# A change to a kernel

A Trainium2 kernel in raw Bass. Each change is traced through the code before it is run; then its result is given, and at the end why.

## The inputs

From the reference program:

~~~python
kernel_name = 'mk_gnn_resnorm_d2_gnn_r8_44e15b'
~~~

The reference program's inputs, by name, type and shape:

~~~text
x: float32 [6250, 128]
src: int32 [100000]
dst: int32 [100000]
edge_type_8: int32 [100000]
L0_gnn_bases: float32 [3, 4, 128, 128]
L0_gnn_comp: float32 [3, 8, 4]
L0_gnn_root: float32 [3, 128, 128]
L0_gnn_bias: float32 [3, 128]
L0_gnn_bn_weight: float32 [2, 128]
L0_gnn_bn_bias: float32 [2, 128]
L1_gnn_W_in: float32 [128, 64]
L1_gnn_b_in: float32 [64]
L1_gnn_W_out: float32 [64, 128]
L1_gnn_b_out: float32 [128]
~~~

## The kernel

This version passes the check below. Parts that the changes do not touch are left out, as marked.

~~~python
from contextlib import ExitStack
import numpy as np
import concourse.bass as bass
from concourse import mybir
ALU = mybir.AluOpType
ACT = mybir.ActivationFunctionType
F32 = mybir.dt.float32
F16 = mybir.dt.float16
BF16 = mybir.dt.bfloat16
I32 = mybir.dt.int32
N, E, D, H = 6250, 100000, 128, 64
R, BASES, LAYERS, HOPS = 8, 4, 3, 3
EPS = 1e-5
BW = 512
NB = -(-N // BW)
NP = NB * BW
NBLK = -(-N // 128)
NROW = NBLK * 128
LAST = N - (NBLK - 1) * 128
EP, EC = 125, 800
assert EP * EC == E
B = 16
Q = B // 2
NG = E // 256 + NB
NT = 2 * NG
NIT = -(-NT // B)
LAST_B = NT - B * (NIT - 1)
CH = 4
NCH = B // CH
LAST_CH = -(-LAST_B // CH)
NCHUNK = NCH * (NIT - 1) + LAST_CH
NTP = CH * NCHUNK
WB = 4
HI = BW // 128
TH = R * HI
DC = 6
DCOLS = DC * NIT * LAYERS
SB = 8
PB = 4
GROUP = 2 * 128
NODST = 1048576.0
NPAIR = R // 2
CROW = 2 * NBLK
CU = 16
CU2 = CU // 2
BY_ACT = 5
SU = 16
SH = SU // 2
EMPTY = 2048
RUNB = -(-NT // 128)
NSI = EC // SU
CUTS = (36, 43, NSI)
PAIR = 2048
# ... lines 54 to 56 left out
def fills(words):
    parts, at = [], 0
    while at < words:
        p = 128 if words - at >= 256 else (words - at) // 2
        per = min(EMPTY, (words - at) // p // 2 * 2)
        parts.append((at, p, per))
        at += p * per
    return parts
def build(nc, x, src, dst, etype, bases, comp, root, bias, bn_w, bn_b, w_in, b_in, w_out, b_out, out):
    with ExitStack() as ctx:
        def sb(name, shape, dt=F32):
            return ctx.enter_context(nc.sbuf_tensor(name, shape, dt))
        def sem(name):
            return ctx.enter_context(nc.semaphore(name))
        def dram(name, shape, dt=F32):
            return nc.dram_tensor(name, shape, dt).ap()
# ... lines 73 to 77 left out
        inv_sqrt_dram = dram("inv_sqrt", (NROW,))
        xT = sb("xT", [128, NP])
        agg = sb("agg", [128, NP])
        cur = sb("cur", [128, NP])
        bufD = sb("bufD", [128, NP])
        bufE = sb("bufE", [128, NP])
        sel = sb("sel", [128, SB, BW])
        msg = sb("msg", [128, B, D])
        slots = sb("slots", [128, NTP, 2])
# ... lines 87 to 95 left out
        bases_sb = sb("bases_sb", [128, BASES, D])
        comp_sb = sb("comp_sb", [128, LAYERS * R * BASES])
        root_sb = sb("root_sb", [128, LAYERS, D])
        bias_sb = sb("bias_sb", [128, LAYERS])
        bn_sb = sb("bn_sb", [128, 2, LAYERS - 1])
        w_in_sb = sb("w_in_sb", [128, 2 * H])
        w_out_sb = sb("w_out_sb", [2 * H, D])
        b_in_sb = sb("b_in_sb", [2 * H, 1])
        b_out_sb = sb("b_out_sb", [128, 1])
        iota = sb("iota", [128, BW])
        iota_types = sb("iota_types", [128, 3 * TH])
        iota16 = sb("iota16", [128, R * NBLK], F16)
        iota_group = sb("iota_group", [128, NTP // 2])
        ident = sb("ident", [128, 128])
        ident16 = sb("ident16", [128, 128], BF16)
        ones = sb("ones", [128, 128])
        mean_w = sb("mean_w", [128, 128])
        earlier = sb("earlier", [128, 128])
        zeros16 = sb("zeros16", [128, BW], F16)
        eps = sb("eps", [128, 1])
        stage_idx = sb("stage_idx", [128, B], I32)
        stage_addr = sb("stage_addr", [EP, SU], I32)
        stage_pay = sb("stage_pay", [EP, SU, 2])
        hist = sb("hist", [EP, NB + 1])
        small = sb("small", [128, 8, 16])
        small_i = sb("small_i", [128, 2, 16], I32)
        group_f = sb("group_f", [128, NTP // 2])
        stats = sb("stats", [128, NB, 6])
        moments = sb("moments", [128, 2])
        affine = sb("affine", [128, 4])
        def part(buf, at, cols, rows=EP, dt=F32):
            v = buf[0:rows, at:at + cols]
            return v if dt is F32 else v.bitcast(dt)
        src_i = part(bufD, 0, EC, dt=I32)
        dst_i = part(bufD, EC, EC, dt=I32)
        type_i = part(bufD, 2 * EC, EC, dt=I32)
        bucket_i = part(bufD, 3 * EC, EC, dt=I32)
        block_i = part(bufD, 4 * EC, EC, dt=I32)
        type_block = part(bufD, 5 * EC, EC)
        dst_low = part(bufD, 6 * EC, EC)
        bucket_f = part(bufD, 7 * EC, EC)
        inv_f = part(bufD, 0, R * NBLK, rows=128)
        rest_f = part(bufD, 512, 512, rows=CROW)
        inv_parts = part(bufD, 1024, 768, rows=CROW, dt=BF16).rearrange("p (a n) -> p a n", a=3)
        src_block = part(bufD, 4 * EC, DCOLS)
        src_low = part(bufD, 4 * EC + DCOLS, DCOLS)
        AT = 4 * EC + 2 * DCOLS
        DHOT = NBLK + 1 + 128
        degree_hot = part(bufD, AT, DC * DHOT // 2, dt=F16).rearrange("p (u n) -> p u n", u=DC)
        AT += DC * DHOT // 2
        deg_f = part(bufD, AT, 128, rows=NBLK)
        deg_r = part(bufD, AT + 128, 128, rows=NBLK)
        deg_out = part(bufD, AT + 256, 128, rows=NBLK)
        late_runs = bufD[:, 0:RUNB * 256].rearrange("p (j e w) -> p j e w", j=RUNB, w=2)
        in_bucket = part(bufE, 0, EC)
        running = part(bufE, EC, EC)
        position = part(bufE, 2 * EC, EC)
        term = part(bufE, 3 * EC, EC)
        HOT = R * NBLK + 128
        hot = part(bufE, 0, CU * HOT // 2, dt=F16).rearrange("p (u n) -> p u n", u=CU)
        away = part(bufE, CU * HOT // 2, CU * 64, dt=F16).rearrange("p (u n) -> p u n", u=CU)
        inv_count = bufE[0:3 * TH, 0:NB * 64].bitcast(BF16)
        inv_count_from = bufE[0:3 * TH, 0:PAIR // 2 + 64].bitcast(BF16)
        AT = NB * 64
# ... lines 160 to 170 left out
        rows = cur[:, 0:NROW].rearrange("p (b d) -> p b d", d=D)
        staging = sel[:, :, :].rearrange("p s n -> p (s n)")
        table_stage = staging.rearrange("p (s n) -> p s n", s=4)
        hop_stage = staging.rearrange("p (s n) -> p s n", s=8)
        empty = staging[:, 0:EMPTY].rearrange("p (t w) -> p t w", w=2)
        runs = msg[:, :, :].rearrange("p b d -> p (b d)")[:, 0:RUNB * 256].rearrange("p (j e w) -> p j e w", j=RUNB, w=2)
        psum = ctx.enter_context(nc.psum_tensor("psum", [128, 8, 512], F32))
# ... lines 178 to 180 left out
        empty_set, empty_out = sem("empty_set"), sem("empty_out")
        x_turned, x_kept = sem("x_turned"), sem("x_kept")
        hist_ready, base_ready = sem("hist_ready"), sem("base_ready")
        places_ready = sem("places_ready")
        placing = {k: sem(f"placing_{k}") for k in ("dst", "src")}
        rows_ready, rows_out = sem("rows_ready"), sem("rows_out")
        plan_ready, moved = sem("plan_ready"), sem("moved")
        dst_rank, rank_step = sem("dst_rank"), sem("rank_step")
        dst_placed, runs_in, runs_turned = sem("dst_placed"), sem("runs_in"), sem("runs_turned")
        degree_ready, degrees = sem("degree_ready"), sem("degrees")
        hot_ready, counted = sem("hot_ready"), sem("counted")
        keys_ready, away_ready, low_ready = sem("keys_ready"), sem("away_ready"), sem("low_ready")
        inv_found, inv_turned = sem("inv_found"), sem("inv_turned")
        inv_ready, inv_out, deg_ready, root_ready = sem("inv_ready"), sem("inv_out"), sem("deg_ready"), sem("root_ready")
        deg_done, deg_out_s, inv_clear, inv_in = sem("deg_done"), sem("deg_out_s"), sem("inv_clear"), sem("inv_in")
        scale_clear, scale_in = sem("scale_clear"), sem("scale_in")
        written = {k: [sem(f"written_{k}{h}") for h in range(2)] for k in ("dst", "src")}
        slots_ready = sem("slots_ready")
        weights_ready = sem("weights_ready")
        table_mm, table_act, table_dve = sem("table_mm"), sem("table_act"), sem("table_dve")
        table_out = [sem(f"table_out{s}") for s in range(4)]
        tables_used = sem("tables_used")
        root_mm, root_kept = sem("root_mm"), sem("root_kept")
        staged = sem("staged")
        gathered = [sem(f"gathered{b}") for b in range(B)]
        sel_ready, summed, added = sem("sel_ready"), sem("summed"), sem("added")
        hot_types, types_turned, types_kept, weight_rows, norms = sem("hot_types"), sem("types_turned"), sem("types_kept"), sem("weight_rows"), sem("norms")
        var_ready, std_ready, affine_ready, act_layer = sem("var_ready"), sem("std_ready"), sem("affine_ready"), sem("act_layer")
        ln_in, ln_mean, ln_centred, ln_square = sem("ln_in"), sem("ln_mean"), sem("ln_centred"), sem("ln_square")
        ln_var, ln_std, ln_out = sem("ln_var"), sem("ln_std"), sem("ln_out")
        squares_used, first_kept = sem("squares_used"), sem("first_kept")
        proj_mm, proj_kept, hop_scaled = sem("proj_mm"), sem("proj_kept"), sem("hop_scaled")
        hop_turned, hop_kept = sem("hop_turned"), sem("hop_kept")
        hop_out = [sem(f"hop_out{s}") for s in range(8)]
        agg_clear = sem("agg_clear")
        out_mm, out_biased = sem("out_mm"), sem("out_biased")
        out_turned, out_kept = sem("out_turned"), sem("out_kept")
        stored = sem("stored")
        passed = sem("passed")
        chunk = [slice(c * BW, (c + 1) * BW) for c in range(NB)]
        live = [slice(c * BW, min((c + 1) * BW, N)) for c in range(NB)]
        NXT = -(-NBLK // 4)
        HB = 7
        assert NBLK % HB == 0
        NHB = NBLK // HB
        CONVS = LAYERS + HOPS
        CONSTANTS = 14
        EMPTIES = ((edge_rows[E:2 * E, :], 2 * E), (placed["src"], 256 * NT), (placed["dst"], 2 * (128 * NT + E)))
        EMPTY_OUT = 16 * sum(len(fills(words)) for _, words in EMPTIES)
        PARAMS = 8 + LAYERS + 2 * (LAYERS - 1)
        blocks_of = [range(4 * m, min(4 * m + 4, NBLK)) for m in range(NXT)]
        def tiles(k, i, b=0):
            return NT * k + B * i + b
        def groups_of(k, i, q=0):
            return NG * k + Q * i + q
        def chunks(k, i, c=0):
            return NCHUNK * k + NCH * i + c
        def gathers(k, i, b):
            return 16 * ((NIT if b < LAST_B else NIT - 1) * k + i + 1)
        def turn_loop(engine, turn):
            with engine.Fori(0, NIT - 1) as i:
                turn(i, B)
            turn(NIT - 1, LAST_B)
        def apart(engine):
            engine.sem_inc(passed, 1)
        block = ctx.enter_context(nc.Block())
        @block.sync
        def _(sp):
            sp.dma_start(bases_sb[:, :, :], bases[0].rearrange("b i o -> i b o")).then_inc(bases_in, 16)
            sp.dma_start(comp_sb[:, :], comp.rearrange("(a l) r b -> a (l r b)", a=1).to_broadcast([128, LAYERS * R * BASES])).then_inc(bases_in, 16)
            sp.dma_start(dst_i, dst.rearrange("(p c) -> p c", p=EP)).then_inc(edges_in, 16)
            sp.dma_start(type_i, etype.rearrange("(p c) -> p c", p=EP)).then_inc(edges_in, 16)
# ... lines 253 to 263 left out
            for layer in range(LAYERS):
                sp.dma_start(bias_sb[:, layer:layer + 1], bias[layer].rearrange("(o a) -> o a", a=1)).then_inc(params_in, 16)
            for layer in range(LAYERS - 1):
                sp.dma_start(bn_sb[:, 0, layer:layer + 1], bn_w[layer].rearrange("(o a) -> o a", a=1)).then_inc(params_in, 16)
                sp.dma_start(bn_sb[:, 1, layer:layer + 1], bn_b[layer].rearrange("(o a) -> o a", a=1)).then_inc(params_in, 16)
            for half in range(2):
                here = slice(half * H, (half + 1) * H)
                sp.dma_start(w_in_sb[:, here], w_in).then_inc(params_in, 16)
                sp.dma_start(w_out_sb[here, :], w_out).then_inc(params_in, 16)
                sp.dma_start(b_in_sb[here, :], b_in.rearrange("(p a) -> p a", a=1)).then_inc(params_in, 16)
            sp.dma_start(b_out_sb[:, :], b_out.rearrange("(p a) -> p a", a=1)).then_inc(params_in, 16)
            def table(layer):
                for nb in range(NBLK):
                    n = NBLK * layer + nb
                    sp.wait_ge(table_act, n + 1)
                    if layer:
                        sp.wait_ge(table_dve, NBLK * (layer - 1) + nb + 1)
                    sp.dma_start(msg_table[nb * 128 * R:(nb + 1) * 128 * R, :].rearrange("(p r) d -> p (r d)", r=R),
                                 table_stage[:, n % 4, :]).then_inc(table_out[n % 4], 16)
            def load_runs(k, runs):
                for j in range(RUNB):
                    p = min(128, NT - j * 128)
                    sp.dma_start(runs[0:p, j, :, :].rearrange("p e w -> p (e w)"),
                                 placed[k][j * 128 * 128:(j * 128 + p) * 128, :].rearrange("(p e) w -> p (e w)", p=p)).then_inc(runs_in, 16)
# ... lines 288 to 308 left out
            for h in range(HI):
                sp.dma_start(inv_count[h:3 * TH:HI, 0:full * 128].rearrange("p (b n) -> p b n", n=128),
                             by_type[:, 0:full * BW].rearrange("a (b n) -> a b n", n=BW)[:, :, h * 128:(h + 1) * 128]).then_inc(inv_in, 16)
            sp.dma_start(inv_count[0:3 * TH:HI, full * 128:(full + 1) * 128], by_type[:, full * BW:NROW]).then_inc(inv_in, 16)
            for layer in range(1, LAYERS):
                sp.wait_ge(weights_ready, layer)
# ... lines 315 to 323 left out
            def load_scale():
                sp.dma_start(bufE[0:H, 0:NROW], inv_sqrt_dram.rearrange("(a n) -> a n", a=1).to_broadcast([H, NROW])).then_inc(scale_in, 16)
            load_scale()
            for hop in range(HOPS):
# ... lines 328 to 346 left out
        def _(pool):
            g = nc.gpsimd
            g.memset(empty[:, :, 0], 0.0).then_inc(empty_set, 1)
            g.memset(empty[:, :, 1], NODST).then_inc(empty_set, 1)
            g.memset(ones[:, :], 1.0).then_inc(constants, 1)
            g.memset(ident[:, :], 0.0).then_inc(constants, 1)
            g.memset(ident16[:, :], 0.0).then_inc(constants, 1)
            g.memset(zeros16[:, :], 0.0).then_inc(constants, 1)
            g.memset(eps[:, :], EPS).then_inc(constants, 1)
            g.memset(mean_w[:, :], 1.0 / D).then_inc(constants, 1)
            g.iota(iota[:, :], [[1, BW]], base=0, channel_multiplier=0, allow_small_or_imprecise_dtypes=True).then_inc(constants, 1)
            g.iota(iota16[:, :], [[1, R * NBLK]], base=0, channel_multiplier=0, allow_small_or_imprecise_dtypes=True).then_inc(constants, 1)
            g.iota(iota_group[:, :], [[1, NTP // 2]], base=0, channel_multiplier=0, allow_small_or_imprecise_dtypes=True).then_inc(constants, 1)
            g.iota(iota_types[:, :], [[0, 3], [1, TH]], base=0, channel_multiplier=0, allow_small_or_imprecise_dtypes=True).then_inc(constants, 1)
            pool.wait_ge(constants, 10)
            for m in (ident, ident16):
# ... lines 363 to 367 left out
            def place(k, first, last):
                def turn(i, peeled=False):
                    for h in range(2):
                        if not peeled:
                            pool.wait_ge(written[k][h], 16 * SH * i)
                        here = slice(h * SH, (h + 1) * SH)
                        g.tensor_copy(stage_addr[:, here], address[k][:, bass.ds(SU * i + h * SH, SH)]).then_inc(placing[k], 1)
                        g.tensor_copy(stage_pay[:, here, :], payload[k][:, bass.ds(SU * i + h * SH, SH), :]).then_inc(placing[k], 1)
                        pool.wait_ge(placing[k], 4 * i + 2 * h + 2)
                        apart(pool)
                        for c in range(h * SH, (h + 1) * SH):
                            g.indirect_dma_start(out=placed[k][0:128 * NT, :], out_offset=bass.IndirectOffsetOnAxis(ap=stage_addr[:, c:c + 1], axis=0),
                                                 in_=stage_pay[:, c, :], in_offset=None).then_inc(written[k][h], 16)
# ... lines 381 to 385 left out
            def gather(k):
                table, width = (msg_table, D) if k < LAYERS else (hop_table, H)
                def turn(i, n):
                    for b in range(n):
                        if b % CH == 0:
                            pool.wait_ge(staged, chunks(k, i, b // CH) + 1)
                        pool.wait_ge(summed, tiles(k, i, b) + 1)
                        apart(pool)
                        g.indirect_dma_start(out=msg[:, b, 0:width], out_offset=None, in_=table,
                                             in_offset=bass.IndirectOffsetOnAxis(ap=stage_idx[:, b:b + 1], axis=0)).then_inc(gathered[b], 16)
                turn_loop(pool, turn)
            def squares(n):
                for c in range(NB):
                    at = NB * n + c
                    pool.wait_ge(ln_centred, at + 1)
                    if c >= 4:
                        pool.wait_ge(ln_var, at - 3)
                    g.tensor_tensor(sel[:, c % 4, :], agg[:, chunk[c]], agg[:, chunk[c]], ALU.mult).then_inc(ln_square, 1)
            pool.wait_ge(empty_out, EMPTY_OUT)
            pool.wait_ge(places_ready, 1)
# ... lines 406 to 428 left out
        def _(act):
            a = nc.scalar
            def stage(i, c):
                a.copy(stage_idx[:, c * CH:(c + 1) * CH], slots[:, bass.ds(B * i + c * CH, CH), 0]).then_inc(staged, 1)
# ... lines 433 to 440 left out
                def ahead(i, n):
                    for c in range(n):
                        for b in range(c * CH, (c + 1) * CH):
                            act.wait_ge(gathered[b], gathers(k, i, b))
                        stage(i + 1, c)
# ... lines 446 to 448 left out
            def count_low():
                o = R * NBLK
                act.wait_ge(keys_ready, 1)
                def half(i, h, peeled=False):
                    for u in range(CU2 * h, CU2 * h + BY_ACT):
                        last = a.activation(away[:, u, :], iota16[0:EP, 0:128], ACT.Abs, bias=dst_low[:, bass.ds(CU * i + u, 1)], scale=-1.0)
                    last.then_inc(away_ready, 1)
                    act.wait_ge(away_ready, 2 * i + h + 1)
                    if not peeled:
                        act.wait_ge(counted, CU * i + CU2 * h + BY_ACT - CU)
                    a.activation(hot[:, CU2 * h:CU2 * h + BY_ACT, o:o + 128], away[:, CU2 * h:CU2 * h + BY_ACT, :],
                                 ACT.Relu, bias=ones[0:EP, 0:1], scale=-1.0).then_inc(low_ready, 1)
                for h in range(2):
                    half(0, h, peeled=True)
                with act.Fori(1, EC // CU) as i:
                    for h in range(2):
                        half(i, h)
            def keep_types():
                act.sem_inc(types_kept, WB)
                def keep(i, c):
                    act.wait_ge(types_turned, WB + WB * i + c + 1)
                    act.wait_ge(weight_rows, WB * i + c + 1)
                    a.copy(type_rows[:, c, :], psum[0:3 * TH, 4 + c, :]).then_inc(types_kept, 1)
                with act.Fori(0, NCHUNK // WB) as i:
                    for c in range(WB):
                        keep(i, c)
                for c in range(NCHUNK % WB):
                    keep(NCHUNK // WB, c)
            def table(layer):
                for nb in range(NBLK):
                    n = NBLK * layer + nb
                    act.wait_ge(table_mm, n + 1)
                    if n >= 4:
                        act.wait_ge(table_out[n % 4], 16 * (n // 4))
                    if layer == 0:
                        a.copy(table_stage[:, n % 4, 512:1024], psum[:, 2 * (n % 3) + 1, :])
                    a.copy(table_stage[:, n % 4, 0:512], psum[:, 2 * (n % 3), :]).then_inc(table_act, 1)
            def root_part(layer):
                for c in range(NB):
                    act.wait_ge(root_mm, NB * layer + c + 1)
                    a.activation(agg[:, chunk[c]], psum[:, c % 6, :], ACT.Identity, bias=bias_sb[:, layer:layer + 1]).then_inc(root_kept, 1)
            act.wait_ge(params_in, 16 * PARAMS)
            act.wait_ge(constants, CONSTANTS)
            for m in range(NXT):
                act.wait_ge(x_turned, m + 1)
                w = len(blocks_of[m]) * 128 if m < NXT - 1 else LAST
                a.copy(xT[:, m * BW:m * BW + w], psum[:, m % 4, 0:w]).then_inc(x_kept, 1)
            act.wait_ge(empty_out, EMPTY_OUT)
            table(0)
            root_part(0)
            act.wait_ge(rows_ready, 1)
            act.dma_start(edge_rows[0:E, :].rearrange("(p c) w -> p (c w)", p=EP), payload["dst"][:, :, :].rearrange("p c w -> p (c w)")).then_inc(rows_out, 16)
            count_low()
            keep_types()
            for layer in range(LAYERS):
                conv(layer)
                if layer == LAYERS - 1:
                    act.wait_ge(deg_ready, 1)
                    a.activation(deg_r, deg_r, ACT.Sqrt).then_inc(root_ready, 1)
                    break
                act.wait_ge(var_ready, layer + 1)
                a.activation(affine[:, 0:1], moments[:, 1:2], ACT.Sqrt, bias=eps[:, 0:1]).then_inc(std_ready, 1)
                act.wait_ge(affine_ready, layer + 1)
                for c in range(NB):
                    a.activation(cur[:, live[c]], agg[:, live[c]], ACT.Relu, bias=affine[:, 3:4], scale=affine[:, 2:3]).then_inc(act_layer, 1)
                table(layer + 1)
                root_part(layer + 1)
            def deviations(n):
                for c in range(NB):
                    at = NB * n + c
                    act.wait_ge(ln_var, at + 1)
                    if c >= 4:
                        act.wait_ge(ln_out, at - 3)
                    a.activation(sel[:, 4 + c % 4, :], psum[:, 4 + c % 4, :], ACT.Sqrt, bias=eps[:, 0:1]).then_inc(ln_std, 1)
            deviations(0)
            act.wait_ge(deg_out_s, 16)
            for c in range(NB):
                act.wait_ge(proj_mm, c + 1)
                a.activation(cur[0:H, chunk[c]], psum[0:H, c % 4, :], ACT.Identity, bias=b_in_sb[0:H, 0:1]).then_inc(proj_kept, 1)
                a.activation(bufD[H:2 * H, chunk[c]], psum[H:2 * H, c % 4, :], ACT.Identity, bias=b_in_sb[H:2 * H, 0:1]).then_inc(first_kept, 1)
            for hop in range(HOPS):
                for m in range(NHB):
                    act.wait_ge(hop_turned, NHB * hop + m + 1)
                    if hop:
                        act.wait_ge(hop_out[m], 16 * hop)
                    a.copy(hop_stage[:, m, 0:HB * H], psum[:, m, 0:HB * H]).then_inc(hop_kept, 1)
                conv(LAYERS + hop)
            for c in range(NB):
                act.wait_ge(out_mm, c + 1)
                a.activation(cur[:, chunk[c]], psum[:, c % 8, :], ACT.Identity, bias=b_out_sb[:, 0:1], scale=1.0 / (HOPS + 1)).then_inc(out_biased, 1)
            deviations(1)
            for m in range(NXT):
                act.wait_ge(out_turned, m + 1)
                w = len(blocks_of[m]) * D
                a.copy(cur[:, m * BW:m * BW + w], psum[:, m % 4, 0:w]).then_inc(out_kept, 1)
        @block.tensor
        def _(pe):
            t = nc.tensor
            pe.sem_inc(summed, B)
            pe.sem_inc(added, PB)
            pe.sem_inc(types_turned, WB)
            pe.sem_inc(weight_rows, WB)
            pe.sem_inc(degrees, DC)
            pe.wait_ge(constants, CONSTANTS)
            pe.wait_ge(rows_in, 32)
            for m in range(NXT):
                if m >= 4:
                    pe.wait_ge(x_kept, m - 3)
                for j, nb in enumerate(blocks_of[m]):
                    p = 128 if nb < NBLK - 1 else LAST
                    last = t.transpose(psum[:, m % 4, j * 128:j * 128 + p], rows[0:p, nb, :], ident[0:p, 0:p])
                last.then_inc(x_turned, 1)
            def edges_before(n):
                pe.wait_ge(hist_ready, n + 1)
                t.matmul(psum[0:EP, 6, 0:NB], earlier[0:EP, 0:EP], hist[:, 0:NB], start=True, stop=True)
                t.matmul(psum[:, 7, 0:NB + 1], ones[0:EP, :], hist[:, :], start=True, stop=True).then_inc(base_ready, 1)
            def count_types():
                def product(low, high, **flags):
                    return t.matmul(psum[:, 4, 0:R * NBLK], low, high, skip_group_check=True, **flags)
                product(zeros16[0:EP, 0:128], zeros16[0:EP, 0:R * NBLK], start=True, stop=False)
                with pe.Fori(0, EC // CU) as i:
                    for u in range(CU):
# ... lines 571 to 573 left out
                        product(hot[:, u, R * NBLK:R * NBLK + 128], hot[:, u, 0:R * NBLK], start=False, stop=False).then_inc(counted, 1)
                product(zeros16[0:EP, 0:128], zeros16[0:EP, 0:R * NBLK], start=False, stop=True).then_inc(counted, 1)
                pe.wait_ge(inv_found, 1)
                for j in range(NPAIR):
                    last = t.transpose(psum[0:CROW, 5, j * 128:(j + 1) * 128], inv_f[:, j * CROW:(j + 1) * CROW], ident[:, :])
                last.then_inc(inv_turned, 1)
            def edge_weights():
                pe.wait_ge(inv_in, 16 * (HI + 1))
                def turn_types(i, c):
                    pe.wait_ge(hot_types, WB * i + c + 1)
                    pe.wait_ge(types_kept, WB * i + c + 1)
                    for j in range(CH):
                        last = t.matmul(psum[0:3 * TH, 4 + c, j * 128:(j + 1) * 128], type_hot[:, c * CH + j, :],
                                        ident16[:, :], start=True, stop=True)
                    last.then_inc(types_turned, 1)
                def spread_weights(i, c):
                    pair = pe.value_load(bucket_pairs[0:1, bass.ds(WB * i + c, 1)], min_val=0, max_val=PAIR * PAIR - 1)
                    columns = (pair & (PAIR - 1), pair >> (PAIR.bit_length() - 1))
                    pe.wait_ge(types_kept, WB + WB * i + c + 1)
                    pe.wait_ge(norms, WB * i + c + 1)
                    apart(pe)
                    for j in range(CH):
                        last = t.matmul(psum[:, c, j * 128:(j + 1) * 128], type_rows[:, c, j * 128:(j + 1) * 128],
                                        inv_count_from[:, bass.ds(columns[j // 2], 128)], start=True, stop=True)
                    last.then_inc(weight_rows, 1)
                for c in range(WB):
# ... lines 600 to 611 left out
            def turn_runs(n, runs):
                pe.wait_ge(runs_in, 16 * RUNB * (n + 1))
                for w in range(2):
                    for j in range(RUNB):
                        p = min(128, NT - j * 128)
                        last = t.transpose(psum[:, 2 * w + j // 4, j % 4 * 128:j % 4 * 128 + p], runs[0:p, j, :, w], ident[0:p, 0:p])
                last.then_inc(runs_turned, 1)
            def table_blocks(layer, source, first, last_block):
                for nb in range(first, last_block):
                    n = NBLK * layer + nb
                    if nb >= 3:
                        pe.wait_ge(table_act, n - 2)
                        if layer:
                            pe.wait_ge(table_dve, n - 2 - NBLK)
                    if layer:
                        pe.wait_ge(act_layer, NB * (layer - 1) + nb // 4 + 1)
                    for half in range(2):
                        last = t.matmul(psum[:, 2 * (n % 3) + half, :], source[:, nb * 128:(nb + 1) * 128],
                                        weights[:, half * 4:half * 4 + 4, :].rearrange("p r d -> p (r d)"), start=True, stop=True)
                    last.then_inc(table_mm, 1)
            def root_product(layer, source):
                pe.wait_ge(table_act, NBLK * (layer + 1))
                if layer:
                    pe.wait_ge(table_dve, NBLK * layer)
                for c in range(NB):
                    if c >= 6:
                        pe.wait_ge(root_kept, NB * layer + c - 5)
                    t.matmul(psum[:, c % 6, :], root_sb[:, layer, :], source[:, chunk[c]], start=True, stop=True).then_inc(root_mm, 1)
            def degree(block, low, **flags):
                return t.matmul(psum[0:NBLK, 7, 0:128], block, low, skip_group_check=True, **flags)
            def conv(k):
                width = D if k < LAYERS else H
                if k < LAYERS:
                    pe.wait_ge(root_kept, NB * (k + 1))
                def turn(i, n):
                    for b in range(n):
                        pe.wait_ge(sel_ready, tiles(k, i, b) + 1)
                        pe.wait_ge(gathered[b], gathers(k, i, b))
                        if b % 2 == 0:
                            pe.wait_ge(added, groups_of(k, i, b // 2) + 1)
                        t.matmul(psum[0:width, b // 2 % PB, :], msg[:, b, 0:width], sel[:, b % SB, :],
                                 start=b % 2 == 0, stop=b % 2 == 1).then_inc(summed, 1)
                        if k < LAYERS and b < DC:
                            pe.wait_ge(degree_ready, DC * (NIT * k + i) + b + 1)
                            u = degree_hot[:, b, :]
                            degree(u[:, 0:NBLK], u[:, NBLK + 1:NBLK + 129], start=False, stop=False).then_inc(degrees, 1)
                turn_loop(pe, turn)
            def moments_of(n):
                for c in range(NB):
                    at = NB * n + c
                    pe.wait_ge(ln_in, at + 1)
                    if c >= 4:
                        pe.wait_ge(ln_centred, at - 3)
                    t.matmul(psum[:, c % 4, :], mean_w[:, :], agg[:, chunk[c]], start=True, stop=True).then_inc(ln_mean, 1)
                for c in range(NB):
                    at = NB * n + c
                    pe.wait_ge(ln_square, at + 1)
                    if c >= 4:
                        pe.wait_ge(ln_std, at - 3)
                    t.matmul(psum[:, 4 + c % 4, :], mean_w[:, :], sel[:, c % 4, :], start=True, stop=True).then_inc(ln_var, 1)
            pe.wait_ge(x_kept, NXT)
            pe.wait_ge(weights_ready, 1)
            table_blocks(0, xT, 0, NBLK // 3)
            edges_before(0)
            table_blocks(0, xT, NBLK // 3, NBLK)
            edges_before(1)
            root_product(0, xT)
            pe.wait_ge(root_kept, NB)
            count_types()
            turn_runs(0, runs)
            pe.wait_ge(slots_ready, 1)
            edge_weights()
            pe.wait_ge(norms, WB + NCHUNK)
            degree(zeros16[0:EP, 0:NBLK], zeros16[0:EP, 0:128], start=True, stop=False)
            for layer in range(LAYERS):
                conv(layer)
                if layer < LAYERS - 1:
                    pe.wait_ge(weights_ready, layer + 2)
                    table_blocks(layer + 1, cur, 0, NBLK)
                    root_product(layer + 1, cur)
            degree(zeros16[0:EP, 0:NBLK], zeros16[0:EP, 0:128], start=False, stop=True).then_inc(degrees, 1)
            pe.wait_ge(added, PB + groups_of(LAYERS, 0))
            turn_runs(1, late_runs)
            pe.wait_ge(slots_ready, 2)
            moments_of(0)
            for c in range(NB):
                pe.wait_ge(ln_out, c + 1)
                if c >= 4:
                    pe.wait_ge(first_kept, c - 3)
                t.matmul(psum[:, c % 4, :], w_in_sb[:, :], xT[:, chunk[c]], start=True, stop=True).then_inc(proj_mm, 1)
            for hop in range(HOPS):
                for m in range(NHB):
# ... lines 704 to 706 left out
                    for j in range(HB):
                        nb = m * HB + j
                        last = t.transpose(psum[:, m, j * H:(j + 1) * H], cur[0:H, nb * 128:(nb + 1) * 128], ident[0:H, 0:H])
                    last.then_inc(hop_turned, 1)
                pe.wait_ge(hop_kept, NHB * (hop + 1))
                conv(LAYERS + hop)
            for c in range(NB):
                pe.wait_ge(hop_scaled, NB * HOPS + c + 1)
                if c >= 8:
                    pe.wait_ge(out_biased, c - 7)
                t.matmul(psum[:, c % 8, :], w_out_sb[:, :], bufD[:, chunk[c]], start=True, stop=True).then_inc(out_mm, 1)
            pe.wait_ge(out_biased, NB)
            moments_of(1)
            for m in range(NXT):
                pe.wait_ge(ln_out, NB + m + 1)
                if m >= 4:
                    pe.wait_ge(out_kept, m - 3)
                for j, nb in enumerate(blocks_of[m]):
                    last = t.transpose(psum[:, m % 4, j * 128:(j + 1) * 128], xT[:, nb * 128:(nb + 1) * 128], ident[:, :])
                last.then_inc(out_turned, 1)
        @block.vector
        def _(dve):
            v = nc.vector
            steps = [0]
            def link(ins):
                steps[0] += 1
                ins.then_inc(dve_step, 1)
                dve.wait_ge(dve_step, steps[0])
            def make_weights(layer):
# ... lines 736 to 738 left out
                for b in range(BASES):
                    for r in range(R):
                        at = (layer * R + r) * BASES + b
                        factor = comp_sb[:, at:at + 1]
                        if b == 0:
                            last = v.tensor_scalar(weights[:, r, :], bases_sb[:, b, :], factor, None, ALU.mult)
                        else:
                            last = v.scalar_tensor_tensor(out=weights[:, r, :], in0=bases_sb[:, b, :], scalar=factor,
                                                          in1=weights[:, r, :], op0=ALU.mult, op1=ALU.add)
                        if b == BASES - 1 and r == R - 1:
                            last.then_inc(weights_ready, 1)
                        elif r == R - 1 or b == BASES - 1:
                            link(last)
            dve.sem_inc(norms, WB)
            link(v.memset(xT[:, N:NP], 0.0))
            make_weights(0)
            dve.wait_ge(edges_in, 64)
            link(v.memset(hist[:, :], 0.0))
            dve.wait_ge(constants, CONSTANTS)
            whole, shifted = (small_i[:, j, 0:NB] for j in range(2))
            totals, groups, upto, first, base = (small[:, j, 0:NB] for j in range(5))
            def plan_groups(k, n):
                dve.wait_ge(base_ready, n + 1)
# ... lines 762 to 809 left out
            link(v.tensor_copy(payload["dst"][:, :, 1], dst_i))
            v.scalar_tensor_tensor(out=payload["dst"][:, :, 0], in0=src_i, scalar=float(R), in1=type_i, op0=ALU.mult, op1=ALU.add).then_inc(rows_ready, 1)
            link(v.tensor_scalar(bucket_i, dst_i, shift, None, ALU.logical_shift_right))
            link(v.tensor_copy(bucket_f, bucket_i))
# ... lines 814 to 827 left out
                def rank_link(ins):
                    ranked[0] += 1
                    ins.then_inc(rank_step, 1)
                    dve.wait_ge(rank_step, ranked[0])
# ... lines 832 to 838 left out
            def hot_turn(i, peeled=False):
                for u in range(CU):
                    if not peeled:
                        dve.wait_ge(counted, CU * i + u + 1 - CU)
                    last = v.tensor_scalar(hot[:, u, 0:o], iota16[0:EP, 0:o], type_block[:, bass.ds(CU * i + u, 1)], None, ALU.is_equal)
                    if u % CU2 >= BY_ACT:
                        last = v.tensor_scalar(hot[:, u, o:o + 128], iota16[0:EP, 0:128], dst_low[:, bass.ds(CU * i + u, 1)], None, ALU.is_equal)
                    last.then_inc(hot_ready, 1)
# ... lines 847 to 855 left out
            link(v.tensor_scalar(inv_f, psum[:, 4, 0:R * NBLK], 1.0, None, ALU.max))
            v.reciprocal(inv_f, inv_f).then_inc(inv_found, 1)
            v.memset(inv_count, 0.0).then_inc(inv_clear, 1)
            dve.wait_ge(inv_turned, 1)
# ... lines 860 to 866 left out
            def keep_slots(k, n):
                dve.wait_ge(runs_turned, n + 1)
                if n == 0:
                    link(v.memset(slots[:, NT:NTP, 0], 0.0))
                    link(v.memset(slots[:, NT:NTP, 1], NODST))
                for h, (lo, hi) in enumerate(((0, BW), (BW, NT))):
                    link(v.tensor_copy(slots[:, lo:hi, 0], psum[:, h, 0:hi - lo]))
                    last = v.scalar_tensor_tensor(out=slots[:, lo:hi, 1].rearrange("p (g t) -> p g t", t=2),
                                                  in0=bucket[k][:, lo // 2:hi // 2].unsqueeze(2).to_broadcast([128, (hi - lo) // 2, 2]),
                                                  scalar=-float(HI), in1=psum[:, 2 + h, 0:hi - lo].rearrange("p (g t) -> p g t", t=2),
                                                  op0=ALU.mult, op1=ALU.add)
                    if h == 0:
                        link(last)
                last.then_inc(slots_ready, 1)
                dve.wait_ge(slots_ready, n + 1)
            def table(layer):
                for nb in range(NBLK):
                    n = NBLK * layer + nb
                    dve.wait_ge(table_mm, n + 1)
                    if n >= 4:
                        dve.wait_ge(table_out[n % 4], 16 * (n // 4))
                    v.tensor_copy(table_stage[:, n % 4, 512:1024], psum[:, 2 * (n % 3) + 1, :]).then_inc(table_dve, 1)
            def conv(k):
# ... lines 890 to 898 left out
                def select(i, b):
                    dve.wait_ge(summed, B + tiles(k, i, b) + 1 - SB)
                    column = bass.ds(B * i + b, 1)
                    weight = (norm[:, column], ALU.is_equal, ALU.mult) if k < LAYERS else (None, ALU.is_equal)
                    v.tensor_scalar(sel[:, b % SB, :], iota[:, :], slots[:, column, 1], *weight).then_inc(sel_ready, 1)
                    if k < LAYERS and b < DC:
                        at = DC * (NIT * k + i) + b
                        dve.wait_ge(degrees, at + 1)
                        u = degree_hot[:, b, :]
                        v.tensor_scalar(u[:, 0:NBLK], iota16[0:EP, 0:NBLK], src_block[:, bass.ds(at, 1)], None, ALU.is_equal)
                        v.tensor_scalar(u[:, NBLK + 1:NBLK + 129], iota16[0:EP, 0:128], src_low[:, bass.ds(at, 1)], None,
                                        ALU.is_equal).then_inc(degree_ready, 1)
                def add(i, q, column):
                    dve.wait_ge(summed, B + tiles(k, i) + 2 * q + 2)
                    dve.wait_ge(added, PB + groups_of(k, i, q))
                    at = agg[0:width, bass.ds(column * HI, BW)]
                    v.tensor_tensor(at, at, psum[0:width, q % PB, :], ALU.add).then_inc(added, 1)
                def turn(i, n):
                    columns = []
                    for q in range(n // 2):
                        columns.append(dve.value_load(bucket[which][0:1, bass.ds(Q * i + q, 1)], min_val=0, max_val=(NB - 1) * 128))
                        select(i, 2 * q)
                        select(i, 2 * q + 1)
                        if q >= 2:
                            add(i, q - 2, columns[q - 2])
                    add(i, n // 2 - 2, columns[-2])
                    add(i, n // 2 - 1, columns[-1])
                turn_loop(dve, turn)
                dve.wait_ge(added, PB + groups_of(k + 1, 0))
            def edge_weights():
                def hot_types_of(i, c):
                    dve.wait_ge(types_turned, WB * i + c + 1)
                    v.tensor_tensor(type_hot[:, c * CH:(c + 1) * CH, :],
                                    type_f[:, bass.ds((WB * i + c) * CH, CH)].unsqueeze(2).to_broadcast([128, CH, 3 * TH]),
                                    iota_types[:, :].unsqueeze(1).to_broadcast([128, CH, 3 * TH]), ALU.is_equal).then_inc(hot_types, 1)
                def take(i, c):
                    dve.wait_ge(weight_rows, WB + WB * i + c + 1)
                    dve.wait_ge(norms, WB * i + c + 1)
                    for j in range(CH):
                        at = bass.ds((WB * i + c) * CH + j, 1)
                        last = v.scalar_tensor_tensor(out=unread[:, c * CH + j, :], in0=iota[:, 0:128], scalar=low_f[:, at],
                                                      in1=psum[:, c, j * 128:(j + 1) * 128], op0=ALU.is_equal, op1=ALU.mult,
                                                      accum_out=norm[:, at])
                    last.then_inc(norms, 1)
                for c in range(WB):
                    hot_types_of(0, c)
                turns, rest = divmod(NCHUNK, WB)
                with dve.Fori(1, turns) as i:
                    for c in range(WB):
                        hot_types_of(i, c)
                        take(i - 1, c)
                for c in range(WB):
                    if c < rest:
                        hot_types_of(turns, c)
                    take(turns - 1, c)
                for c in range(rest):
                    take(turns, c)
                dve.wait_ge(norms, WB + NCHUNK)
            def normalise(n, other):
                base = NB * n
                for c in range(NB):
                    if n:
                        dve.wait_ge(out_biased, c + 1)
                    v.tensor_tensor(agg[:, chunk[c]], xT[:, chunk[c]], other[:, chunk[c]], ALU.add).then_inc(ln_in, 1)
                for c in range(NB):
                    dve.wait_ge(ln_mean, base + c + 1)
                    v.tensor_tensor(agg[:, chunk[c]], agg[:, chunk[c]], psum[:, c % 4, :], ALU.subtract).then_inc(ln_centred, 1)
                for c in range(NB):
                    dve.wait_ge(ln_std, base + c + 1)
                    link(v.reciprocal(sel[:, 4 + c % 4, :], sel[:, 4 + c % 4, :]))
                    v.tensor_tensor(xT[:, chunk[c]], agg[:, chunk[c]], sel[:, 4 + c % 4, :], ALU.mult).then_inc(ln_out, 1)
            keep_slots("dst", 0)
            link(v.tensor_copy(type_t, slots[:, :, 0]))
            link(v.tensor_scalar(type_t, type_t, R - 1, None, ALU.bitwise_and))
            link(v.tensor_copy(key_t, slots[:, :, 1]))
            link(v.tensor_scalar(high_t, key_t, 7, None, ALU.logical_shift_right))
            link(v.tensor_scalar(key_t, key_t, 127, None, ALU.bitwise_and))
            link(v.scalar_tensor_tensor(out=type_f, in0=type_t, scalar=float(HI), in1=high_t, op0=ALU.mult, op1=ALU.add))
            link(v.tensor_copy(low_f, key_t))
            edge_weights()
            for layer in range(LAYERS):
                if layer + 1 < LAYERS:
                    make_weights(layer + 1)
                conv(layer)
                if layer == 0:
                    v.memset(bufE[0:H, NROW:NP], 0.0).then_inc(scale_clear, 1)
                if layer == LAYERS - 1:
                    break
                for c in range(NB):
                    last = v.bn_stats(stats[:, c, :], agg[:, live[c]])
                link(last)
                v.bn_aggr(moments[:, :], stats[:, :, :].rearrange("p c s -> p (c s)")).then_inc(var_ready, 1)
                dve.wait_ge(std_ready, layer + 1)
                link(v.reciprocal(affine[:, 1:2], affine[:, 0:1]))
                link(v.tensor_tensor(affine[:, 2:3], affine[:, 1:2], bn_sb[:, 0, layer:layer + 1], ALU.mult))
                link(v.tensor_tensor(affine[:, 0:1], moments[:, 0:1], affine[:, 2:3], ALU.mult))
                v.tensor_tensor(affine[:, 3:4], bn_sb[:, 1, layer:layer + 1], affine[:, 0:1], ALU.subtract).then_inc(affine_ready, 1)
                table(layer + 1)
            dve.wait_ge(degrees, DC + DCOLS + 1)
            link(v.tensor_copy(deg_f, psum[0:NBLK, 7, 0:128]))
            v.tensor_scalar(deg_r, deg_f, 1.0, None, ALU.max).then_inc(deg_ready, 1)
            dve.wait_ge(root_ready, 1)
            link(v.reciprocal(deg_r, deg_r))
            v.scalar_tensor_tensor(out=deg_out, in0=deg_f, scalar=0.0, in1=deg_r, op0=ALU.is_gt, op1=ALU.mult).then_inc(deg_done, 1)
            keep_slots("src", 1)
            normalise(0, agg)
            dve.wait_ge(scale_in, 16)
            scale, sums, scaled, edge_sums = bufE[0:H, :], bufD[0:H, :], cur[0:H, :], agg[0:H, :]
            for c in range(NB):
                dve.wait_ge(proj_kept, c + 1)
                v.tensor_tensor(scaled[:, chunk[c]], scaled[:, chunk[c]], scale[:, chunk[c]], ALU.mult).then_inc(hop_scaled, 1)
            dve.wait_ge(hop_scaled, NB)
            link(v.tensor_tensor(scale, scale, scale, ALU.mult))
            for hop in range(HOPS):
                link(v.memset(edge_sums, 0.0))
# ... lines 1014 to 1016 left out
                for c in range(NB):
                    v.tensor_tensor(scaled[:, chunk[c]], edge_sums[:, chunk[c]], scale[:, chunk[c]], ALU.mult).then_inc(hop_scaled, 1)
                if hop == 0:
                    link(v.tensor_copy(sums, edge_sums))
# ... lines 1021 to 1026 left out
            for c in range(NB):
                link(v.tensor_tensor(sums[:, chunk[c]], sums[:, chunk[c]], edge_sums[:, chunk[c]], ALU.add))
                v.tensor_tensor(sums[:, chunk[c]], sums[:, chunk[c]], scale[:, chunk[c]], ALU.mult).then_inc(hop_scaled, 1)
            normalise(1, cur)
_INS = ["x", "src", "dst", "edge_type_8", "L0_gnn_bases", "L0_gnn_comp", "L0_gnn_root", "L0_gnn_bias", "L0_gnn_bn_weight",
        "L0_gnn_bn_bias", "L1_gnn_W_in", "L1_gnn_b_in", "L1_gnn_W_out", "L1_gnn_b_out"]
def kernel(**inputs):
    import concourse.bacc as bacc
    from concourse.bass_utils import run_bass_kernel_spmd
    nc = bacc.Bacc("TRN2", target_bir_lowering=False, num_devices=1)
    arrays, args = {}, []
    for name in _INS:
        a = np.ascontiguousarray(inputs[name])
        arrays[f"in_{name}"] = a
        args.append(nc.dram_tensor(f"in_{name}", a.shape, mybir.dt.from_np(a.dtype), kind="ExternalInput").ap())
    args.append(nc.dram_tensor("out", (N, D), F32, kind="ExternalOutput").ap())
    build(nc, *args)
    return run_bass_kernel_spmd(nc, [arrays], core_ids=[0]).results[0]["out"]
~~~

## The check

Each version is built for the chip and then run in the instruction-level simulator with its race detector on. The run must end, and the outputs must be finite and agree with the reference within bounds. A version can fail by a data race, a semaphore race, a deadlock, NaN or inf, wrong values, a read of memory that it has not written, or a refusal by the build. The simulator fills memory that was never written with NaN and refuses most reads of bytes that still belong to an earlier tile.

## Change 1, to the kernel above

~~~diff
--- before.py
+++ after.py
@@ -123,6 +123,7 @@
         stats = sb("stats", [128, NB, 6])
         moments = sb("moments", [128, 2])
         affine = sb("affine", [128, 4])
+        deviation = sb("deviation", [128, NB * HI])
         def part(buf, at, cols, rows=EP, dt=F32):
             v = buf[0:rows, at:at + cols]
             return v if dt is F32 else v.bitcast(dt)
@@ -208,6 +209,7 @@
         var_ready, std_ready, affine_ready, act_layer = sem("var_ready"), sem("std_ready"), sem("affine_ready"), sem("act_layer")
         ln_in, ln_mean, ln_centred, ln_square = sem("ln_in"), sem("ln_mean"), sem("ln_centred"), sem("ln_square")
         ln_var, ln_std, ln_out = sem("ln_var"), sem("ln_std"), sem("ln_out")
+        ln_diagonal, ln_spread = sem("ln_diagonal"), sem("ln_spread")
         squares_used, first_kept = sem("squares_used"), sem("first_kept")
         proj_mm, proj_kept, hop_scaled = sem("proj_mm"), sem("proj_kept"), sem("hop_scaled")
         hop_turned, hop_kept = sem("hop_turned"), sem("hop_kept")
@@ -517,9 +519,8 @@
                 for c in range(NB):
                     at = NB * n + c
                     act.wait_ge(ln_var, at + 1)
-                    if c >= 4:
-                        act.wait_ge(ln_out, at - 3)
-                    a.activation(sel[:, 4 + c % 4, :], psum[:, 4 + c % 4, :], ACT.Sqrt, bias=eps[:, 0:1]).then_inc(ln_std, 1)
+                    here = slice(c * HI, (c + 1) * HI)
+                    a.activation(deviation[:, here], psum[:, 4, here], ACT.Sqrt, bias=eps[:, 0:1]).then_inc(ln_std, 1)
             deviations(0)
             act.wait_ge(deg_out_s, 16)
             for c in range(NB):
@@ -663,12 +664,23 @@
                     if c >= 4:
                         pe.wait_ge(ln_centred, at - 3)
                     t.matmul(psum[:, c % 4, :], mean_w[:, :], agg[:, chunk[c]], start=True, stop=True).then_inc(ln_mean, 1)
-                for c in range(NB):
+                def variances(c):
                     at = NB * n + c
                     pe.wait_ge(ln_square, at + 1)
-                    if c >= 4:
-                        pe.wait_ge(ln_std, at - 3)
-                    t.matmul(psum[:, 4 + c % 4, :], mean_w[:, :], sel[:, c % 4, :], start=True, stop=True).then_inc(ln_var, 1)
+                    for j in range(HI):
+                        last = t.matmul(psum[:, 4, c * HI + j:c * HI + j + 1], sel[:, c % 4, j * 128:(j + 1) * 128], mean_w[:, 0:1], start=True, stop=True)
+                    last.then_inc(ln_var, 1)
+                def spread(c):
+                    at = NB * n + c
+                    pe.wait_ge(ln_diagonal, at + 1)
+                    if c >= 3:
+                        pe.wait_ge(ln_out, at - 2)
+                    t.matmul(psum[:, 5 + c % 3, :], ones[:, :], sel[:, 4 + c % 4, :], start=True, stop=True).then_inc(ln_spread, 1)
+                for c in range(NB + 2):
+                    if c < NB:
+                        variances(c)
+                    if c >= 2:
+                        spread(c - 2)
             pe.wait_ge(x_kept, NXT)
             pe.wait_ge(weights_ready, 1)
             table_blocks(0, xT, 0, NBLK // 3)
@@ -963,10 +975,18 @@
                 for c in range(NB):
                     dve.wait_ge(ln_mean, base + c + 1)
                     v.tensor_tensor(agg[:, chunk[c]], agg[:, chunk[c]], psum[:, c % 4, :], ALU.subtract).then_inc(ln_centred, 1)
-                for c in range(NB):
-                    dve.wait_ge(ln_std, base + c + 1)
-                    link(v.reciprocal(sel[:, 4 + c % 4, :], sel[:, 4 + c % 4, :]))
-                    v.tensor_tensor(xT[:, chunk[c]], agg[:, chunk[c]], sel[:, 4 + c % 4, :], ALU.mult).then_inc(ln_out, 1)
+                for c in range(NB + 2):
+                    if c < NB:
+                        dve.wait_ge(ln_std, base + c + 1)
+                        here = deviation[:, c * HI:(c + 1) * HI]
+                        link(v.reciprocal(here, here))
+                        if c >= 4:
+                            dve.wait_ge(ln_spread, base + c - 3)
+                        v.tensor_tensor(sel[:, 4 + c % 4, :].rearrange("p (b n) -> p b n", n=128), ident[:, :].unsqueeze(1).to_broadcast([128, HI, 128]),
+                                        here.unsqueeze(2).to_broadcast([128, HI, 128]), ALU.mult).then_inc(ln_diagonal, 1)
+                    if c >= 2:
+                        dve.wait_ge(ln_spread, base + c - 1)
+                        v.tensor_tensor(xT[:, chunk[c - 2]], agg[:, chunk[c - 2]], psum[:, 5 + (c - 2) % 3, :], ALU.mult).then_inc(ln_out, 1)
             keep_slots("dst", 0)
             link(v.tensor_copy(type_t, slots[:, :, 0]))
             link(v.tensor_scalar(type_t, type_t, R - 1, None, ALU.bitwise_and))
~~~

### Trace

1. The hunks, in order.
   - Allocation: adds `deviation`, `[128, NB * HI]`. With NB = 13 and HI = 4 that is 52 fp32 columns, 208 bytes per partition.
   - Semaphores: adds `ln_diagonal` and `ln_spread`.
   - ScalarE `deviations`: drops the `ln_out` wait. The Sqrt reads `psum[:, 4, here]` and writes `deviation[:, here]`.
   - TensorE `moments_of`: `variances(c)` writes four single columns of bank 4 and drops the `ln_std` wait. `spread(c)` writes banks 5, 6 and 7. The loop has 15 trips.
   - VectorE `normalise`: takes the reciprocal in `deviation`, builds diagonals in `sel` slots 4 to 7, and multiplies from banks 5 to 7 two trips later.

2. Allocation. The growth is 208 bytes and two semaphores; no total can be formed from the printed lines. The name `deviation` is written first by the Sqrt, and VectorE reads it after `dve.wait_ge(ln_std, base + c + 1)`. No unwritten read arises there.

3. Mathematics of `variances`. The stationary operand is `sel[:, c % 4, j * 128:(j + 1) * 128]`, 128 features by 128 nodes, and the moving operand is `mean_w[:, 0:1]`. The output is 128 nodes by one column, the variance of each node. Chunk 12 uses columns 48 to 51, inside the 512 of the bank. Each matmul is a complete group with `start=True, stop=True`. A later start clears the written bits of the whole bank, but the Trainium skill's PSUM page says that the data stays, and no column is accumulated onto. The values survive.

4. Mathematics of `spread`. The diagonal tile is `ident` times the reciprocal of a node's deviation, laid out as `[128, 4, 128]`. `ones` transposed times it gives every partition the column sum, which is the reciprocal of the node in that column. Multiplying `agg` by it is the wanted normalisation. Bank 5 + c % 3 takes 512 fp32 columns, exactly one bank. The VectorE multiply has one PSUM input and one SBUF input; the diagonal build has two SBUF inputs, both starting at partition 0. The operands are legal.

5. Can the pipeline deadlock? First trips on TensorE: variances(0), variances(1), variances(2), spread(0), variances(3), spread(1). Spread(0) needs `ln_diagonal` 1, which VectorE raises in trip 0 after `ln_std` 1, which needs only variances(0). Middle trip c = 6: variances(6) needs `ln_square` 7. The Pool gets there after `ln_var` 3, already met. Spread(4) needs `ln_diagonal` 5 and `ln_out` 2. VectorE builds diagonal 4 after `ln_spread` 1, and `ln_out` 2 came in its trip 3, after spread(1). Last trips 13 and 14 run spread(11) and spread(12) while VectorE waits for `ln_spread` 12 and 13. Every wait looks backward, so no cycle is seen.

6. Reuse of the buffers. Diagonal slot 4 is rewritten at c = 4 after `ln_spread` 1, so spread(0) has read it. Bank 5 is rewritten by spread(3) after `ln_out >= at - 2`, value 1, so the multiply of chunk 0 has read it. Pool's `sel[:, c % 4, :]` at c = 4 waits for `ln_var` 1, raised by the last of chunk 0's four matmuls; matmuls complete in program order. For n = 1 each of these values is offset by 13. Earlier users of banks 4 to 7 end before `pe.wait_ge(out_biased, NB)` in that pass. Before n = 0, VectorE's read of bank 7 into `deg_f` precedes its `keep_slots("src", 1)`, whose `slots_ready` value 2 TensorE awaits. These are ordered.

7. The waits removed. ScalarE's `ln_out` wait protected the old `sel` slot that the Sqrt wrote; `deviation` gives each chunk its own columns, so within one pass nothing needs it. Between passes, the n = 1 Sqrt follows `ln_var`, `ln_square` and `ln_centred`, the last raised by VectorE after all its n = 0 reads. This removal closes.
   TensorE's `ln_std` wait kept a bank from being written while ScalarE still read it. Before, chunk c used bank 4 + c % 4, so reuse came four chunks later and was guarded. Now all thirteen chunks share bank 4.

8. Is anything left that orders TensorE's writes to bank 4 against ScalarE's reads of it? Chunk 0: four matmuls write columns 0 to 3, and the last raises `ln_var` to 1. ScalarE passes `act.wait_ge(ln_var, at + 1)` and reads `psum[:, 4, 0:4]` on all 128 partitions. TensorE goes straight on to variances(1), whose only wait is `pe.wait_ge(ln_square, at + 1)`, value 2. Pool writes squares 0 to 3 without any wait on `ln_var` or `ln_std`; its sole wait there is `ln_centred`. So `ln_square` 2 may already stand, and columns 4 to 7 of bank 4 are written while the Sqrt of chunk 0 reads columns 0 to 3. Variances(2) is the same.

9. Does a spread close it for later chunks? Before variances(3), TensorE waits for `ln_diagonal` 1, which implies `ln_std` 1 only. The reads of chunks 1 and 2 may still be running. At a middle chunk, variances(6) follows spread(3), implying `ln_std` 4, so the reads of chunks 4 and 5 are open. The last, variances(12), leaves 10 and 11 open. The same holds for n = 1.

10. Does it matter that the columns are disjoint? The Trainium skill's PSUM page says that two engines on one bank and quadrant at once collide even at disjoint columns, a TensorE write against a ScalarE read included, and that guarding must go by bank and not by address. All 128 partitions are used by both sides, so every quadrant overlaps. Bytes alone would show no overlap; the bank does.

11. The neighbouring banks. VectorE's multiply reads banks 5 to 7 while TensorE may write another of them or bank 4. VectorE's subtraction of the mean uses banks 0 to 3, and `ln_centred` guards its reuse. Only bank 4 is unguarded.

12. Weighing. The mathematics, counts, slot reuse and progress hold on the printed lines. The one fault is bank 4, written by TensorE for chunk c + 1 while ScalarE reads chunk c, with no semaphore between them, and it is met at chunk 1 of the first `moments_of`. The forecast is a data race in the form of a PSUM bank conflict. The remaining doubt is whether the detector counts disjoint columns of a bank as a conflict.

Verdict before the run: it fails with a data race (chance of passing: 10 in 100).

### Result

The version failed with a data race.

~~~text
PsumBankConflict: PSUM bank conflict (core 0): Activation READ(psum) and the earlier PE WRITE(psum) both use PSUM bank 4, partitions 0-31, and nothing orders them: the earlier instruction is PE instruction #6199 and engine Activation is only synchronized with PE instructions through #6191.
Prior Instruction I-6048 :  PE Matmult out=[dt.float32@psum_set+2059:[[4096, 128], [1, 1]]] in=[dt.float32@mean_w_set:[[128, 128], [1, 1]], dt.float32@sel_set+1408:[[4096, 128], [1, 128]]] start_tensor_calc=True stop_tensor_calc=True tile_size=(128, 128) tile_position=(0, 0)  update:S[ln_var]++1
Current Instruction I-3672 : ACT Activation wait:S[ln_var]>=1 out=[dt.float32@deviation_set:[[52, 128], [1, 4]]] in=[dt.float32@psum_set+2048:[[4096, 128], [1, 4]], dt.float32@eps_set:[[1, 128], [1, 1]], 1, 0] func=ActivationFunctionType.Sqrt  update:S[ln_std]++1
~~~

## Trying a fix

Steps 8 and 9 found this. PE #6199 writes `psum_set+2059`, column 11 of bank 4: chunk 2, `j` = 3. Activation, at `ln_var` 1, reads columns 0 to 3 and knows PE only through #6191. TensorE needs `ln_std` of chunk c - 1 before each later `variances(c)`.

~~~diff
--- before.py
+++ after.py
@@ -668,4 +668,6 @@
                     at = NB * n + c
                     pe.wait_ge(ln_square, at + 1)
+                    if c:
+                        pe.wait_ge(ln_std, at)
                     for j in range(HI):
                         last = t.matmul(psum[:, 4, c * HI + j:c * HI + j + 1], sel[:, c % 4, j * 128:(j + 1) * 128], mean_w[:, 0:1], start=True, stop=True)
~~~

Value `at` of `ln_std` means that the Sqrt of chunk c - 1 has read bank 4, and ScalarE's next read waits for the new `ln_var`. That Sqrt needs only the preceding variances, so the added wait makes no cycle. Banks 5 to 7 keep their `ln_out` guard. The patch adds no space or semaphore. The remaining risk is a padded node with a NaN deviation, which the diagonal product would spread through its block; initialisation in left-out lines likely prevents it. Chance of passing: 88 in 100.

The patched version passed the check.

The run confirms that the patch cures the conflict, in both passes of `moments_of`; the patched version was not run on a chip. It gives up the overlap of the matmuls of `variances(c)` with the Sqrt of chunk c - 1. Taking banks 0 to 3 in turn, once all means are subtracted and with the old `ln_std` wait from chunk 4 on, is an untested alternative. The forecast's word on padded nodes guessed at left-out lines; the pass shows no wrong values.

## Why change 1 failed

The deciding rule is on the Trainium skill's PSUM page: two engines on one bank and quadrant at the same time collide even at disjoint columns, and the colliding reads mostly return wrong data. Before the change, the banks `4 + c % 4` kept neighbouring chunks apart, and `pe.wait_ge(ln_std, at - 3)` guarded their reuse from chunk 4 on. On the chip the kernel would be affected if the two overlap in time: the page says that the hardware then raises `PSUM_COLLISION` and the run still completes, with status 1004.

The trace in hindsight. Steps 8 to 10 decided it, and they hold: no semaphore runs from the Sqrt back to the next matmuls, and the bank counts, not the column. Step 8 works chunk 1 and adds "Variances(2) is the same"; the reported pair is that second case. The result settles the doubt in step 12: the detector does count disjoint columns of a bank as a conflict. The failing run stopped at this first pair, so the later pairs of step 9 and those of the second pass were not reported on their own; the wait in the patched version covers them too.

To carry over. When a change packs several chunks' matmul results into one PSUM bank that another engine reads, check by bank and quadrant, not by column, that each reader has ended before the next chunk's write.
